# A change to a kernel

A Trainium2 kernel in raw Bass. Each change is traced through the code before it is run; then its result is given, and at the end why.

## The inputs

From the reference program:

~~~python
kernel_name = 'mk_seq_postln_d1_jaxref_r8_2b4ec6'
~~~

The reference program's inputs, by name, type and shape:

~~~text
L0_attn_hidden_states: float32 [8, 1024, 128]
L0_attn_q_w: float32 [1024, 128]
L0_attn_k_w: float32 [256, 128]
L0_attn_v_w: float32 [256, 128]
L0_attn_o_w: float32 [128, 1024]
L0_attn_dw_r: float32 [128, 1, 7]
L0_attn_pw_r: float32 [128, 128]
L0_attn_dw_i: float32 [128, 1, 7]
L0_attn_pw_i: float32 [128, 128]
L0_attn_gate_w: float32 [128, 128]
L0_attn_alpha_raw: float32 [1]
L0_ffn_centroid: float32 [8, 128]
L0_ffn_Wg: float32 [8, 128, 342]
L0_ffn_bg: float32 [8, 342]
L0_ffn_W1: float32 [8, 128, 342]
L0_ffn_b1: float32 [8, 342]
L0_ffn_W2: float32 [8, 342, 128]
L0_ffn_b2: float32 [8, 128]
~~~

## The kernel

This version passes the check below. Parts that the changes do not touch are left out, as marked.

~~~python
from contextlib import ExitStack
import numpy as np
import concourse.bass as bass
from concourse import mybir
P = 128
B, SEQ, D = 8, 1024, 128
C = 64
NC = SEQ // C
FR, FI = C // 2 + 1, C // 2
LOW = 4
HR, HI = FR - LOW, FI - LOW
KS = 7
NH, NKV, HD = 16, 4, 64
NHP = NH // 2
TB = SEQ // P
NT = B * TB
LT = NC * LOW
E, HF, TOPK = 8, 342, 2
HG = HF // 3
# ... lines 20 to 27 left out
WE = 4 * HF
# ... lines 29 to 44 left out
BIG = 3.0e38
# ... lines 46 to 52 left out
def constants():
    n = np.arange(C)
# ... lines 55 to 57 left out
        for f in range(FR):
            fwd[c * C + n, c * C + f] = np.cos(2 * np.pi * f * n / C)
        for f in range(1, FI):
            fwd[c * C + n, c * C + FR + f - 1] = -np.sin(2 * np.pi * f * n / C)
    parts["fwd"] = fwd
    high = np.zeros((P, P))
    for c in range(2):
        for f in range(LOW, FR):
            high[c * HR + f - LOW, c * C + n] = (2 if f < C // 2 else 1) / C * np.cos(2 * np.pi * f * n / C)
        for f in range(LOW, FI):
            high[C + c * HI + f - LOW, c * C + n] = -2 / C * np.sin(2 * np.pi * f * n / C)
        for f in range(LOW):
            high[C + 2 * HI + c * LOW + f, c * C + n] = (2 if f else 1) / C * np.cos(2 * np.pi * f * n / C)
            if f:
                high[2 * HR + c * (LOW - 1) + f - 1, c * C + n] = -2 / C * np.sin(2 * np.pi * f * n / C)
# ... lines 73 to 83 stand in the diff
    return [tuple(sorted((a, (a + d) % E))) for d in range(1, E // 2 + 1) for a in range(E if d < E // 2 else E // 2)]
def halves(a):
    words = np.zeros((P, a.shape[1] + a.shape[1] % 2), np.float32)
    words[:a.shape[0], :a.shape[1]] = a
    return np.ascontiguousarray((words.view(np.uint32) >> 16).astype(np.uint16)).view(np.float32)
def rows_of(a):
    out = np.zeros((P, a.shape[1]))
    out[:a.shape[0]] = a
    return out
def resident_constants():
    parts = {"ident": np.eye(P)}
    parts["rev"] = np.tile(E - np.arange(E), (P, 1))
    parts["part"] = np.arange(P)[:, None]
    cols, order = pair_columns(), pair_order()
    at = np.array([order.index(c) for c in cols])
# ... lines 99 to 107 left out
    first, end = np.full((64, P), BIG), np.full((64, P), -BIG)
    inc = np.zeros((64, E // 2))
    for h in range(2):
        r = slice(32 * h, 32 * h + NPAIR)
        first[r, 64 * h:64 * h + NT] = np.arange(NT) * P
        end[r, 64 * h:64 * h + NT] = np.arange(NT) * P + P
# ... lines 114 to 120 left out
    r = np.arange(BR)
    same, earlier = r[:, None] // CT == r[None, :] // CT, r[:, None] % CT < r[None, :] % CT
# ... lines 123 to 128 left out
    parts["mask"] = halves((r[:, None] % CT == np.arange(CT)[None, :]).astype(float))
    k = np.arange(P)
    half, tile = k // NT, k % NT
    parts["front"] = halves(((tile[:, None] < tile[None, :]) | ((tile[:, None] == tile[None, :]) & (half[:, None] < half[None, :]))).astype(float))
    parts["unit"] = halves(np.tile(np.arange(UPAD) + 1.0, (P, 1)))
    e = 4 * half[:, None] + np.arange(4)[None, :]
    parts["ulhs"] = halves(np.stack([np.tile(tile[:, None], (1, 4)), e, e - E], axis=2).reshape(P, 12).astype(float))
    parts["io4"] = halves(np.tile(np.repeat(np.arange(P), 4), (P, 1)).astype(float))
    parts["tiles"] = halves(np.tile(np.arange(NT), (P, 1)).astype(float))
    return parts
def packed(parts):
    cols, at = {}, 0
# ... lines 141 to 143 left out
    return np.concatenate(list(parts.values()), axis=1).astype(np.float32), cols
def program(nc, x, qw, kw, vw, ow, dwr, pwr, dwi, pwi, gw, alpha, cent, Wg, bg, W1, b1, W2, b2, cst1, cst2, out):
# ... lines 146 to 151 left out
    with ctx:
        def sb(name, shape, dt=F32):
            return ctx.enter_context(nc.sbuf_tensor(name, shape, dt))
        ps = ctx.enter_context(nc.psum_tensor("ps", [P, 8, 512], F32))
# ... lines 156 to 160 left out
        ident = con("ident")
        wts = sb("wts", [P, E, WE], F32R)
# ... lines 163 to 174 left out
        onesb = sb("onesb", [P, 1], BF16)
        xlast = sb("xlast", [P, TB, D])
        rows_out, rest_in, bias_out, last_out, w_early = (ctx.enter_context(nc.semaphore(k)) for k in ("rows_out", "rest_in", "bias_out", "last_out", "w_early"))
        phase1(nc, locals())
        phase2(nc, locals())
def phase1(nc, g):
    ps, cr, ident, wts = (g[k] for k in ("ps", "cr", "ident", "wts"))
    lg, sq, cn, rows_t, x_t, c1 = (g[k] for k in ("lg", "sq", "cn", "rows_t", "x_t", "c1"))
    rows_out, rest_in, bias_out, last_out, w_early, xlast = (g[k] for k in ("rows_out", "rest_in", "bias_out", "last_out", "w_early", "xlast"))
    ctx = ExitStack()
    with ctx:
        def sb(name, shape, dt=F32):
            return ctx.enter_context(nc.sbuf_tensor(name, shape, dt))
        def sem(name):
# ... lines 189 to 196 stand in the diff
        owT = sb("owT", [P, NKV, 2, D])
        pwT = sb("pwT", [P, 3, D])
        cT = sb("cT", [P, C])
        cT2 = sb("cT2", [P, E])
        ones = sb("ones", [P, P])
        dw = sb("dw", [P, 2, KS])
        al = sb("al", [P, 1])
        alz = sb("alz", [P, 1])
        araw = sb("araw", [P, 1])
        xt = sb("xt", [P, TB, D])
        xres = sb("xres", [P, TB, D])
        x1s = sb("x1s", [P, TB, D])
        XF = sb("XF", [P, NC, C])
        XR, XI = XF[:, :, 0:FR], XF[:, :, FR:C]
        XL = sb("XL", [P, 2, 2, LT])
        YR = sb("YR", [P, NC, HR])
        YI = sb("YI", [P, NC, HI])
        G = sb("G", [P, 2, TB, C])
        QB = sb("QB", [P, 2, NHP, LT])
        kT = sb("kT", [P, NKV, 2, LT])
        VB = sb("VB", [P, 2, NKV, 2, HD])
        xln = sb("xln", [P, 2, LT])
# ... lines 219 to 225 stand in the diff
        PT = sb("PT", [P, 2, NKV, P])
        OT = sb("OT", [P, NKV, 2, 2, LT])
        VT = sb("VT", [P, TB, 2, C])
        Vs = sb("Vs", [P, TB, D])
        x1T = sb("x1T", [P, TB, P])
        bn = sb("bn", [P, TB, 6])
        mv = sb("mv", [P, TB, 2])
        vh = sb("vh", [P, TB])
        y0 = sb("y0", [P, TB])
        ya = sb("ya", [P, TB])
        yb = sb("yb", [P, TB])
        c15 = sb("c15", [P, TB])
        c0 = sb("c0", [P, TB])
        cm = sb("cm", [P, TB])
# ... lines 240 to 245 left out
        braw = sb("braw", [E, 2 * HF])
        bhi = sb("bhi", [E, 2 * HF], F32R)
        blo = sb("blo", [E, 2 * HF], F32R)
        parts = nc.dram_tensor("bias_parts", (2, E, 2 * HF), F32).ap()
        st = sb("st", [P, 2 * HF])
        stl = sb("stl", [P, 2 * HF])
        w2 = g["w2s"][:, :, :].rearrange("p e (k d) -> p e k d", k=3)
        raw = VT[:, :, :, :].rearrange("p a i b -> p (a i b)")
        raw2 = Vs[:, :, :].rearrange("p a b -> p (a b)")
        raw3 = x1T[:, :, :].rearrange("p a b -> p (a b)")
        s = {k: sem("p1_" + k) for k in (
            "const_in", "ct_zero", "top_two", "last_seed", "last_x1", "last_root", "last_rstd", "sqrt_early", "bias_in", "bias_split", "raw_in", "raw3_in", "x_in", "xres_in", "w_in", "prep_mm", "prep_cp", "prep_cst", "prep_al", "dw_in",
            "dft_done", "proj_done", "s_done", "pt_done", "ot_done", "a_done", "vt_done", "pw_done",
            "z_done", "t_done", "r_done", "mean_done",
            "xr_ev", "q_ev", "k_ev", "v_ev", "gelu_done", "pt_ev", "ot_ev", "exp_done", "vs_ev", "gate_done", "tan_done",
            "x1t_ev", "whi_done", "wsub_done", "xln_ev", "w2_in",
            "xl_done", "conv", "conv_done", "max_done", "sub_done", "sum_done", "rec_done", "al_done", "vg_done", "zs_done",
            "bn_done", "bn_seen", "mv_done", "seed_done", "x1_done", "lg_ev", "sq_done", "wlo_done",
# ... lines 264 to 270 stand in the diff
        for j in range(8):
            preps.append((raw2[:, j * P:(j + 1) * P], P))
        for j in range(8):
            preps.append((kvr[0:E if j == 7 else P, j, :], E if j == 7 else P))
        def steps(eng, step, tail):
            step(0, True, False, False)
            step(1, True, True, False)
            step(2, True, True, True)
            with eng.Fori(3, B) as s_:
                step(s_, True, True, True)
            tail()
        block = ctx.enter_context(nc.Block())
# ... lines 283 to 292 stand in the diff
            sp.dma_start(kvr[:, 5, :], g["pwi"]).then_inc(s["raw3_in"], 16)
            sp.dma_start(kvr[:, 6, :], g["gw"]).then_inc(s["raw3_in"], 16)
            sp.dma_start(kvr[0:E, 7, :], g["cent"]).then_inc(s["raw3_in"], 16)
            def step(t, X, Y, T):
                if X:
                    sp.wait_ge(s["dft_done"], 2 * t)
                    sp.dma_start(xt[:, :, :], x_t[bass.ds(t, 1), :, :, :].rearrange("b p j d -> p (b j) d")).then_inc(s["x_in"], 16)
                    e = bass.ds(t, 1)
                    sp.dma_start(w2[0:HG, e, :, :].rearrange("p a k d -> p (a k) d"), g["W2"][e, :, :].rearrange("a (k p) d -> p (a k) d", p=HG)).then_inc(s["w2_in"], 16)
                    sp.dma_start(w2[HG:HG + 1, e, 0, :].rearrange("p a d -> p (a d)"), g["b2"][e, :]).then_inc(s["w2_in"], 16)
                    if Y:
                        sp.wait_ge(s["whi_done"], t)
                        sp.wait_ge(s["wlo_done"], t)
                    sp.dma_start(st[:, 0:HF], g["Wg"][e, :, :].rearrange("a d h -> d (a h)")).then_inc(s["w_in"], 16)
                    sp.dma_start(st[:, HF:2 * HF], g["W1"][e, :, :].rearrange("a d h -> d (a h)")).then_inc(s["w_in"], 16)
                    for w, a in enumerate((g["Wg"], g["W1"])):
                        last = a[e, D - 1:D, :].rearrange("a d h -> (a d) h").broadcast_to((P, HF))
                        sp.dma_start(stl[:, w * HF:(w + 1) * HF], last).then_inc(s["w_in"], 16)
                if X and not Y:
                    sp.dma_start(cr[:, g["c2"]["gblk"][0]:], g["cst2"][:, g["c2"]["gblk"][0]:]).then_inc(rest_in, 16)
                    sp.dma_start(braw[:, 0:HF], g["bg"]).then_inc(s["bias_in"], 16)
                    sp.dma_start(braw[:, HF:], g["b1"]).then_inc(s["bias_in"], 16)
                if T:
                    sp.wait_ge(s["x1_done"], TB * (t - 1))
                    sp.dma_start(rows_t[bass.ds(t - 2, 1), :, :, 0:D].rearrange("b p j d -> p (b j) d"), x1s[:, :, :]).then_inc(rows_out, 16)
                if Y:
                    if T:
                        sp.wait_ge(s["x1_done"], TB * (t - 1))
                    sp.dma_start(xres[:, :, :], x_t[bass.ds(t - 1, 1), :, :, :].rearrange("b p j d -> p (b j) d")).then_inc(s["xres_in"], 16)
            def tail():
                sp.wait_ge(s["x1_done"], TB * (B - 1))
                sp.dma_start(rows_t[B - 2][:, :, 0:D], x1s[:, :, :]).then_inc(rows_out, 16)
                sp.wait_ge(s["whi_done"], B)
                sp.wait_ge(s["wlo_done"], B)
                for k, part in enumerate((bhi, blo)):
                    sp.wait_ge(s["bias_split"], k + 1)
                    sp.dma_start(parts[k], part[:, :].bitcast(F32)).then_inc(bias_out, 16)
                sp.wait_ge(bias_out, 32)
                for k in range(2):
                    sp.dma_start(wts[D - 1:D, :, 2 * k * HF:2 * (k + 1) * HF].bitcast(F32), parts[k:k + 1]).then_inc(bias_out, 16)
                sp.wait_ge(s["last_x1"], TB)
                sp.dma_start(rows_t[B - 1][:, :, 0:D], xlast[:, :, :]).then_inc(last_out, 16)
            steps(sp, step, tail)
            sp.wait_ge(rows_out, 16 * (B - 1))
            sp.wait_ge(rest_in, 16)
            sp.wait_ge(s["w2_in"], 32 * B)
# ... lines 339 to 345 stand in the diff
                pe.transpose(ps[0:P, i // 4, i % 4 * P:i % 4 * P + r], a, ident[0:r, 0:r]).then_inc(s["prep_mm"], 1)
            pe.wait_ge(s["prep_cp"], 10)
            pe.wait_ge(s["prep_cst"], 3)
            pe.matmul(ps[:, 6, 0:E], ones[:, :], cT2[:, :], start=True, stop=True)
            pe.matmul(ps[:, 6, E:2 * E], ones[:, :], cT[:, 0:E], start=True, stop=True).then_inc(s["prep_mm"], 1)
            pe.wait_ge(s["prep_cp"], 11)
            def step(t, X, Y, T):
                def turned(h):
                    pe.wait_ge(s["x1t_ev"], 2 * (t - 2) + h)
                    for j in range(4):
                        mm = pe.transpose(ps[:, 7, j * P:(j + 1) * P], x1s[:, 4 * h + j, :], ident)
                    mm.then_inc(s["t_done"], 1)
                if Y:
# ... lines 359 to 368 stand in the diff
                    if T:
                        pe.wait_ge(s["vg_done"], 2 * (t - 1))
                    for h in range(2):
                        for j in range(4):
                            mm = pe.matmul(ps[:, h, j * P:(j + 1) * P], xt[:, 4 * h + j, :], fwd, start=True, stop=True)
                        mm.then_inc(s["dft_done"], 1)
                if Y:
                    pe.wait_ge(s["v_ev"], 2 * t)
                    for i in range(2):
                        pe.wait_ge(s["pt_ev"], 2 * (t - 1) + i + 1)
                        for k in range(NKV):
                            mm = pe.matmul(ps[:, 2 + i, k * P:(k + 1) * P], VB[:, i, k, :, :].rearrange("p a e -> p (a e)"),
                                           PT[:, i, k, :], start=True, stop=True)
                        mm.then_inc(s["ot_done"], 1)
                if X:
                    pe.wait_ge(s["xl_done"], 4 * (t + 1))
                    if Y:
                        pe.wait_ge(s["sub_done"], 2 * t)
                    for n in range(NHP):
# ... lines 388 to 391 left out
                    if Y:
                        pe.wait_ge(s["tan_done"], t)
                    for k in range(NKV):
# ... lines 395 to 403 left out
                if Y:
                    pe.wait_ge(s["gelu_done"], 2 * t)
                    if X:
                        pe.wait_ge(s["xr_ev"], 2 * (t + 1))
                    for h in range(2):
                        for i in range(2):
                            mm = pe.matmul(ps[:, h, i * 4 * C:(i + 1) * 4 * C], pwT[:, i, :],
                                           G[:, i, 4 * h:4 * h + 4, :].rearrange("p j f -> p (j f)"), start=True, stop=True)
                        mm.then_inc(s["pw_done"], 1)
                    if X:
                        pe.wait_ge(s["k_ev"], t + 1)
                    pe.wait_ge(s["ot_ev"], 2 * t)
                    for n in range(2 * NKV):
                        mm = pe.matmul(ps[:, 6, 0:P], owT[:, n // 2, n % 2, :], OT[:, n // 2, n % 2, :, :].rearrange("p i t -> p (i t)"),
                                       start=(n == 0), stop=(n == 2 * NKV - 1))
                    mm.then_inc(s["a_done"], 1)
# ... lines 420 to 433 stand in the diff
                    pe.wait_ge(s["x1_done"], TB * (t - 1))
                    turned(0)
                if Y:
                    pe.wait_ge(s["al_done"], t)
                    for h in range(2):
                        pe.wait_ge(s["vg_done"], 2 * (t - 1) + h + 1)
                        for j in range(4):
                            mm = pe.transpose(ps[:, 2 + h, j * P:(j + 1) * P], VT[:, 4 * h + j, :, :].rearrange("p i f -> p (i f)"), ident)
                        mm.then_inc(s["vt_done"], 1)
                if T:
                    turned(1)
                if X:
                    pe.matmul(ps[:, 6, P:P + NC], pwT[:, 2, :], XL[:, 0, 0, 0:LT:LOW], start=True, stop=True).then_inc(s["mean_done"], 1)
                if Y:
                    for h in range(2):
                        pe.wait_ge(s["vs_ev"], 2 * (t - 1) + h + 1)
                        pe.matmul(ps[:, 2 + h, :], inv, Vs[:, 4 * h:4 * h + 4, :].rearrange("p j d -> p (j d)"),
                                  start=True, stop=True).then_inc(s["z_done"], 1)
                if T:
                    if Y and X and isinstance(t, int):
                        pe.wait_ge(s["ct_zero"], 1)
                    pe.wait_ge(s["x1t_ev"], 2 * (t - 1))
                    for j in range(TB):
                        mm = pe.matmul(ps[:, 7, j * C:(j + 1) * C], x1T[:, j, :], cT[:, :], start=True, stop=True)
                    mm.then_inc(s["r_done"], 1)
# ... lines 459 to 467 stand in the diff
                    pe.wait_ge(s["pt_ev"], 2 * (B - 1) + i + 1)
                    for k in range(NKV):
                        mm = pe.matmul(ps[:, 2 + i, k * P:(k + 1) * P], VB[:, i, k, :, :].rearrange("p a e -> p (a e)"),
                                       PT[:, i, k, :], start=True, stop=True)
                    mm.then_inc(s["ot_done"], 1)
                pe.wait_ge(s["gelu_done"], 2 * B)
                for h in range(2):
                    for i in range(2):
                        mm = pe.matmul(ps[:, h, i * 4 * C:(i + 1) * 4 * C], pwT[:, i, :],
                                       G[:, i, 4 * h:4 * h + 4, :].rearrange("p j f -> p (j f)"), start=True, stop=True)
                    mm.then_inc(s["pw_done"], 1)
                pe.wait_ge(s["ot_ev"], 2 * B)
                for n in range(2 * NKV):
                    mm = pe.matmul(ps[:, 6, 0:P], owT[:, n // 2, n % 2, :], OT[:, n // 2, n % 2, :, :].rearrange("p i t -> p (i t)"),
                                   start=(n == 0), stop=(n == 2 * NKV - 1))
                mm.then_inc(s["a_done"], 1)
                pe.wait_ge(s["al_done"], B)
                for h in range(2):
                    pe.wait_ge(s["vg_done"], 2 * (B - 1) + h + 1)
                    for j in range(4):
                        mm = pe.transpose(ps[:, 2 + h, j * P:(j + 1) * P], VT[:, 4 * h + j, :, :].rearrange("p i f -> p (i f)"), ident)
# ... lines 489 to 496 left out
                for h in range(2):
                    for j in range(4):
                        mm = pe.transpose(ps[:, (7, 5)[h], j * P:(j + 1) * P], x1s[:, 4 * h + j, :], ident)
                    mm.then_inc(s["t_done"], 1)
                for h in range(2):
                    pe.wait_ge(s["zs_done"], 2 * (B - 1) + h + 1)
                    for j in range(4):
                        mm = pe.transpose(ps[:, h, j * P:(j + 1) * P], xt[:, 4 * h + j, :], ident)
# ... lines 505 to 516 left out
        def _(act):
# ... lines 518 to 534 left out
            for d in range(2):
                nc.scalar.activation(kwT[:, :, d, :], ps[:, 4, 0:256].rearrange("p (k e) -> p k e", k=NKV), ACT.Copy).then_inc(s["prep_cp"], 1)
# ... lines 537 to 542 left out
            def step(t, X, Y, T):
# ... lines 544 to 547 left out
                def gelu(b, i, first):
                    y, n = ((YR, HR), (YI, HI))[i]
                    act.wait_ge(s["conv_done"], 2 * b + i + 1)
# ... lines 551 to 553 left out
                if Y:
                    for i in range(2):
                        act.wait_ge(s["pt_done"], 2 * (t - 1) + i + 1)
# ... lines 557 to 559 left out
                if X:
                    for h in range(2):
                        act.wait_ge(s["dft_done"], 2 * t + h + 1)
                        act.wait_ge(s["conv_done"], 2 * t)
                        nc.scalar.activation(XF[:, 8 * h:8 * h + 8, :].rearrange("p c f -> p (c f)"), ps[:, h, :], ACT.Copy).then_inc(s["xr_ev"], 1)
                if Y:
                    gelu(t - 1, 1, not T)
                    for i in range(2):
# ... lines 568 to 570 left out
                        nc.scalar.activation(OT[:, :, :, i, :], ps[:, 2 + i, :].rearrange("p (k h t) -> p k h t", k=NKV, h=2),
                                             ACT.Copy).then_inc(s["ot_ev"], 1)
                if X:
                    if Y:
                        act.wait_ge(s["s_done"], 2 * t)
                    else:
                        act.wait_ge(s["prep_cst"], 3)
                    for r in range(2):
                        act.wait_ge(s["proj_done"], 4 * t + r + 1)
                        nc.scalar.activation(QB[:, :, 4 * r:4 * r + 4, :].rearrange("p i n t -> p n i t"),
# ... lines 581 to 583 left out
                    nc.scalar.activation(kT[:, :, :, :].rearrange("p k i t -> p (k i t)"), ps[:, 6, :], ACT.Copy).then_inc(s["k_ev"], 1)
                if X:
                    act.wait_ge(s["proj_done"], 4 * t + 4)
                    for d in range(2):
                        q0 = d * HD
                        nc.scalar.activation(VB[q0:q0 + HD, :, :, d, :], ps[q0:q0 + HD, 7, :].rearrange("p (i k e) -> p i k e", i=2, k=NKV),
# ... lines 590 to 596 left out
                if X:
                    act.wait_ge(s["wsub_done"], t + 1)
                    e = bass.ds(t, 1)
                    nc.scalar.activation(wts[:, e, 0:2 * HF].rearrange("p a h -> p (a h)"), st[:, 0:2 * HF], ACT.Copy).then_inc(s["whi_done"], 1)
                def softmax(i):
                    act.wait_ge(s["sub_done"], 2 * t + i + 1)
                    nc.scalar.activation(Sb[:, i, :, :], Sb[:, i, :, :], ACT.Exp, scale=1.0 / 8).then_inc(s["exp_done"], 1)
# ... lines 604 to 607 left out
                if Y:
# ... lines 609 to 617 left out
                if X:
                    gelu(t, 0, not Y)
                if X:
                    act.wait_ge(s["mean_done"], t + 1)
                    nc.scalar.activation(gtan[:, :], ps[:, 6, P:P + NC], ACT.Tanh, scale=0.5 / C).then_inc(s["tan_done"], 1)
                    act.wait_ge(s["tan_done"], t + 1)
                    if Y:
# ... lines 625 to 627 left out
                    if Y:
# ... lines 629 to 632 left out
            def tail():
                for i in range(2):
                    act.wait_ge(s["pt_done"], 2 * (B - 1) + i + 1)
                    act.wait_ge(s["ot_done"], 2 * (B - 1))
                    nc.scalar.activation(PT[:, i, :, :].rearrange("p k m -> p (k m)"), ps[:, 2 + i, :], ACT.Copy).then_inc(s["pt_ev"], 1)
                act.wait_ge(s["conv_done"], 2 * B)
                act.wait_ge(s["pw_done"], 2 * (B - 1))
                nc.scalar.activation(G[:, 1, :, 0:2 * HI], YI[:, :, :].rearrange("p (j c) f -> p j (c f)", c=2), ACT.Gelu).then_inc(s["gelu_done"], 1)
                for i in range(2):
                    act.wait_ge(s["ot_done"], 2 * (B - 1) + i + 1)
                    act.wait_ge(s["a_done"], B - 1)
                    nc.scalar.activation(OT[:, :, :, i, :], ps[:, 2 + i, :].rearrange("p (k h t) -> p k h t", k=NKV, h=2),
# ... lines 645 to 660 left out
                    act.wait_ge(s["z_done"], 2 * B)
                    nc.scalar.activation(Vs[:, 4 * h:4 * h + 4, :].rearrange("p j d -> p (j d)"), ps[:, h, :], ACT.Copy).then_inc(s["x1t_ev"], 1)
                act.wait_ge(w_early, 1)
                for m, root in ((g["m1"], g["s1"]), (g["m2"], g["s2"])):
                    nc.scalar.activation(root[:, 0:EARLY * CT], m[:, 0:EARLY * CT], ACT.Sqrt).then_inc(s["sqrt_early"], 1)
                act.wait_ge(s["last_rstd"], 1)
                for j in range(TB):
                    nc.scalar.activation(xlast[:, j, :], xt[:, j, :], ACT.Identity, bias=nl[:, j:j + 1], scale=yl[:, j:j + 1]).then_inc(s["last_x1"], 1)
            steps(act, step, tail)
        @block.vector
        def _(dve):
            v = nc.vector
            v.memset(ones[:, :], 1.0).then_inc(s["prep_cst"], 1)
            v.memset(cT[:, E:C], 0.0).then_inc(s["ct_zero"], 1)
            v.memset(VB[:, :, :, :, :], 0.0).then_inc(s["prep_cst"], 1)
# ... lines 676 to 683 stand in the diff
            v.memset(VT[:, :, :, :], 0.0).then_inc(s["prep_cst"], 1)
            dve.wait_ge(s["prep_cst"], 7)
            def conv(t, i, first, taps):
                y, x, n, off = ((YR, XR, HR, LOW), (YI, XI, HI, LOW - 1))[i]
                for k in taps:
                    m = n - k
                    src = x[:, :, off:off + m]
                    w = dw[:, i, KS - 1 - k:KS - k]
                    if k == 0:
                        if not first:
                            dve.wait_ge(s["gelu_done"], 2 * t - 1 + i)
                        v.tensor_scalar(y[:, :, :], src, w, None, ALU.mult).then_inc(s["conv"], 1)
                    else:
                        dve.wait_ge(s["conv"], 14 * t + 7 * i + k)
                        ins = v.scalar_tensor_tensor(out=y[:, :, k:n], in0=src, scalar=w, in1=y[:, :, k:n], op0=ALU.mult, op1=ALU.add)
                        ins.then_inc(s["conv"], 1)
                if KS - 1 in taps:
                    dve.wait_ge(s["conv"], 14 * t + 7 * i + 7)
                    dve.sem_inc(s["conv_done"], 1)
            def logits(t):
                dve.wait_ge(s["r_done"], t - 1)
                v.tensor_copy(lg[:, bass.ds((t - 2) * TB, TB), :], ps[:, 7, :].rearrange("p (j c) -> p j c", j=TB)[:, :, 0:E]).then_inc(s["lg_ev"], 1)
# ... lines 706 to 717 left out
            def step(t, X, Y, T):
                if X:
                    if Y:
# ... lines 721 to 724 left out
                    for d in range(2):
                        for i in range(2):
                            ins = v.tensor_copy(XL[:, i, d, :].rearrange("p (c f) -> p c f", f=LOW)[:, :, i:LOW],
                                                (XR, XI)[i][:, :, 0:LOW - i]).then_inc(s["xl_done"], 1)
# ... lines 729 to 731 left out
                if X:
                    conv(t, 0, not Y, range(KS))
                if Y:
# ... lines 735 to 737 left out
                    for h in range(2):
                        dve.wait_ge(s["pw_done"], 2 * (t - 1) + h + 1)
                        for i, n in enumerate((HR, HI)):
                            ins = v.tensor_tensor(VT[:, 4 * h:4 * h + 4, i, 0:2 * n].rearrange("p j (c f) -> p j c f", c=2),
                                                  ps[:, h, i * 4 * C:(i + 1) * 4 * C].rearrange("p (j m) -> p j m", j=4)[:, :, 0:2 * n].rearrange("p j (c f) -> p j c f", c=2),
                                                  gate[:, 8 * h:8 * h + 8].rearrange("p (j c) -> p j c", c=2).unsqueeze(3).broadcast_to((P, 4, 2, n)), ALU.mult)
                        ins.then_inc(s["vg_done"], 1)
                if X:
                    conv(t, 1, not Y, range(0, 2))
                if Y:
                    dve.wait_ge(s["a_done"], t)
                    dve.wait_ge(s["xln_ev"], t)
                    for i, (first, n) in enumerate(((2 * HI, LOW), (2 * HR, LOW - 1))):
                        ins = v.scalar_tensor_tensor(out=VT[:, :, 1 - i, first:C].rearrange("p j (c f) -> p j c f", c=2),
                                                     in0=ps[:, 6, i * LT:(i + 1) * LT].rearrange("p (j c f) -> p j c f", c=2, f=LOW)[:, :, :, LOW - n:LOW],
                                                     scalar=al[:, 0:1],
                                                     in1=xln[:, i, :].rearrange("p (j c f) -> p j c f", c=2, f=LOW)[:, :, :, LOW - n:LOW],
                                                     op0=ALU.mult, op1=ALU.subtract)
                    ins.then_inc(s["al_done"], 1)
                def scores(i):
                    dve.wait_ge(s["s_done"], 2 * t + i + 1)
                    sc = ps[:, 4 + i, :].rearrange("p (n k) -> p n k", n=NHP)
                    v.tensor_reduce(mx[:, i, :], sc, AX, ALU.max).then_inc(s["max_done"], 1)
                    dve.wait_ge(s["max_done"], 2 * t + i + 1)
                    if Y:
                        dve.wait_ge(s["pn_done"], 2 * t)
                    v.tensor_tensor(Sb[:, i, :, :], sc, mx[:, i, :].unsqueeze(2).broadcast_to((P, NHP, LT)), ALU.subtract).then_inc(s["sub_done"], 1)
                if X:
                    scores(0)
                    conv(t, 1, not Y, range(2, 3))
                    scores(1)
                    conv(t, 1, not Y, range(3, 4))
                if X:
                    for i in range(2):
                        dve.wait_ge(s["exp_done"], 2 * t + i + 1)
                        v.tensor_reduce(sm[:, i, :], Sb[:, i, :, :], AX, ALU.add).then_inc(s["sum_done"], 1)
                        dve.wait_ge(s["sum_done"], 2 * t + i + 1)
                        v.reciprocal(rs[:, i, :], sm[:, i, :]).then_inc(s["rec_done"], 1)
                        if i == 0:
                            conv(t, 1, not Y, range(4, 5))
                if Y:
# ... lines 779 to 785 left out
                if X:
                    conv(t, 1, not Y, range(5, KS))
                if Y:
# ... lines 789 to 797 left out
            def tail():
# ... lines 799 to 801 left out
                for h in range(2):
                    dve.wait_ge(s["pw_done"], 2 * (B - 1) + h + 1)
                    for i, n in enumerate((HR, HI)):
                        ins = v.tensor_tensor(VT[:, 4 * h:4 * h + 4, i, 0:2 * n].rearrange("p j (c f) -> p j c f", c=2),
                                              ps[:, h, i * 4 * C:(i + 1) * 4 * C].rearrange("p (j m) -> p j m", j=4)[:, :, 0:2 * n].rearrange("p j (c f) -> p j c f", c=2),
                                              gate[:, 8 * h:8 * h + 8].rearrange("p (j c) -> p j c", c=2).unsqueeze(3).broadcast_to((P, 4, 2, n)), ALU.mult)
# ... lines 808 to 810 left out
                for i, (first, n) in enumerate(((2 * HI, LOW), (2 * HR, LOW - 1))):
                    ins = v.scalar_tensor_tensor(out=VT[:, :, 1 - i, first:C].rearrange("p j (c f) -> p j c f", c=2),
                                                 in0=ps[:, 6, i * LT:(i + 1) * LT].rearrange("p (j c f) -> p j c f", c=2, f=LOW)[:, :, :, LOW - n:LOW],
                                                 scalar=al[:, 0:1],
                                                 in1=xln[:, i, :].rearrange("p (j c f) -> p j c f", c=2, f=LOW)[:, :, :, LOW - n:LOW],
                                                 op0=ALU.mult, op1=ALU.subtract)
# ... lines 817 to 842 left out
                link(v.tensor_tensor(last, ps[:, 6, 0:TB * E].rearrange("p (j e) -> p j e", j=TB), yl[:, :].unsqueeze(2).broadcast_to((P, TB, E)), ALU.mult))
# ... lines 844 to 846 left out
        def _(pool):
            v = nc.gpsimd
            v.memset(g["onesb"][:, :], 1.0)
            v.memset(g["zb"][:, :], 0.0)
            v.memset(c0[:, :], 0.0)
            v.memset(cm[:, :], -0.5)
            v.memset(c128[:, :], float(D))
            v.memset(c15[:, :], 1.5).then_inc(s["c15_done"], 1)
            pool.wait_ge(s["c15_done"], 1)
            def squares(t):
                pool.wait_ge(s["rstd_done"], t)
                v.tensor_tensor(ya[:, :], y0[:, :], y0[:, :], ALU.mult).then_inc(s["newton"], 1)
                v.tensor_tensor(yb[:, :], mv[:, :, 1], c128[:, :], ALU.mult).then_inc(s["newton"], 1)
                pool.wait_ge(s["newton"], 8 * t)
                v.tensor_tensor(sq[:, bass.ds((t - 1) * TB, TB)], ya[:, :], yb[:, :], ALU.mult).then_inc(s["sq_done"], 1)
            def step(t, X, Y, T):
                if X:
                    pool.wait_ge(s["w_in"], 64 * (t + 1))
# ... lines 865 to 879 stand in the diff
                    pool.wait_ge(s["newton"], 8 * (t - 1) + 1)
                    v.tensor_tensor(ya[:, :], y0[:, :], y0[:, :], ALU.mult).then_inc(s["newton"], 1)
                    pool.wait_ge(s["newton"], 8 * (t - 1) + 2)
                    v.tensor_tensor(yb[:, :], ya[:, :], vh[:, :], ALU.mult).then_inc(s["newton"], 1)
                    pool.wait_ge(s["newton"], 8 * (t - 1) + 3)
                    v.tensor_tensor(yb[:, :], c15[:, :], yb[:, :], ALU.subtract).then_inc(s["newton"], 1)
                    pool.wait_ge(s["newton"], 8 * (t - 1) + 4)
                    v.tensor_tensor(y0[:, :], y0[:, :], yb[:, :], ALU.mult).then_inc(s["newton"], 1)
                    pool.wait_ge(s["newton"], 8 * (t - 1) + 5)
                    v.tensor_tensor(ya[:, :], mv[:, :, 0], y0[:, :], ALU.mult).then_inc(s["newton"], 1)
                    pool.wait_ge(s["newton"], 8 * (t - 1) + 6)
                    v.tensor_tensor(nmr[:, :], c0[:, :], ya[:, :], ALU.subtract).then_inc(s["rstd_done"], 1)
            def tail():
                squares(B - 1)
                pool.wait_ge(s["bias_in"], 32)
                v.tensor_copy(bhi[:, :], braw[:, :]).then_inc(s["bias_split"], 1)
                pool.wait_ge(s["bias_split"], 1)
                v.tensor_tensor(blo[:, :], braw[:, :], bhi[:, :].bitcast(F32), ALU.subtract).then_inc(s["bias_split"], 1)
# ... lines 898 to 904 left out
                v.tensor_tensor(ybl[:, :], c15[:, :], ybl[:, :], ALU.subtract).then_inc(s["last_root"], 1)
# ... lines 906 to 910 left out
                v.tensor_tensor(nl[:, :], c0[:, :], yal[:, :], ALU.subtract).then_inc(s["last_rstd"], 1)
                pool.wait_ge(s["last_rstd"], 1)
                v.tensor_tensor(nc8[:, :, :], nl[:, :].unsqueeze(2).broadcast_to((P, TB, E)), cn[:, 1, :].unsqueeze(1).broadcast_to((P, TB, E)), ALU.mult)\
# ... lines 914 to 919 left out
                v.tensor_tensor(g["df"][:, 0:EARLY * CT], g["s2"][:, 0:EARLY * CT], g["s1"][:, 0:EARLY * CT], ALU.subtract)
            steps(pool, step, tail)
def phase2(nc, g):
    with ExitStack() as ctx:
        xs = ctx.enter_context(nc.sbuf_tensor("xs", [P, NT, ROW], F32))
# ... lines 925 to 936 left out
def top_two(nc, g, lo, hi, link, second):
# ... lines 938 to 943 left out
    def over_e(a):
        return a[:, lo:hi].unsqueeze(2).broadcast_to((P, hi - lo, E))
    def over_t(a):
        return a.unsqueeze(1).broadcast_to((P, hi - lo, E))
    if second:
        link(v.scalar_tensor_tensor(out=part(dist), in0=part(oh1), scalar=-BIG, in1=part(dist), op0=ALU.mult, op1=ALU.add))
# ... lines 950 to 964 left out
    at = 0
# ... lines 966 to 971 left out
def route(nc, g):
    ps, lg, idx, steptab, xs, placed, tabled, weights_out, block, con, short = (
        g[k] for k in ("ps", "lg", "idx", "steptab", "xs", "placed", "tabled", "weights_out", "block", "con", "short"))
# ... lines 975 to 978 left out
    with ExitStack() as ctx:
        def sb(name, shape, dt=F32):
            return ctx.enter_context(nc.sbuf_tensor(name, shape, dt))
# ... lines 982 to 1019 left out
        def _(dve):
# ... lines 1021 to 1043 left out
            link(v.tensor_tensor(hl[:, :, 1], V, hl[:, :, 0], ALU.subtract))
            v.tensor_tensor(R[:, :, :, :, :].rearrange("p c b u t -> p (c b u) t"), hl[:, :, :].rearrange("p a u -> p (a u)").unsqueeze(2).broadcast_to((BR, 2 * NCH * BLK, CT)),
                            short("mask", BR).unsqueeze(1).broadcast_to((BR, 2 * NCH * BLK, CT)), ALU.mult).then_inc(s["split"], 1)
# ... lines 1047 to 1061 left out
            for c in range(4):
                part = slice(c * NQ // 4, (c + 1) * NQ // 4)
                def over_m(a, m):
                    return a.rearrange("p (c j) -> p c j", j=TQ)[:, part, :].unsqueeze(2).broadcast_to((P, NQ // 4, m, TQ))
                def over_c(m):
                    return io4[:, 0:m, :].unsqueeze(1).broadcast_to((P, NQ // 4, m, TQ))
# ... lines 1068 to 1070 left out
                v.tensor_tensor(hihot[:, part, 1, :, :], hieq[:, part, :, :], over_m(short("tiles"), NT), ALU.mult).then_inc(s["high_tile"], 1)
# ... lines 1072 to 1074 left out
                if c == 1:
                    dve.wait_ge(s["upto"], 1)
                    link(v.tensor_tensor(upos[:, :], upto, need[:, :], ALU.mult))
                    v.tensor_tensor(uhot[:, :, :], short("unit").unsqueeze(1).broadcast_to((P, 4, UPAD)), upos[:, :].unsqueeze(2).broadcast_to((P, 4, UPAD)),
# ... lines 1079 to 1127 left out
        def _(pool):
            v = nc.gpsimd
            def weights(k, lo, hi, done):
                def over_e(a):
                    return a[:, lo:hi].unsqueeze(2).broadcast_to((P, hi - lo, E))
# ... lines 1133 to 1140 left out
            v.tensor_tensor(df[:, TE:NT], s2[:, TE:NT], s1[:, TE:NT], ALU.subtract).then_inc(s["difference"], 1)
# ... lines 1142 to 1151 left out
        def _(pe):
# ... lines 1153 to 1180 left out
            for c in range(EARLY):
                pe.matmul(Vc[:, c + 1:NCH, :], short("across", BR), cntb[:, c, :].unsqueeze(1).broadcast_to((BR, NCH - 1 - c, BLK)), start=False, stop=False)
# ... lines 1183 to 1193 left out
            for b in range(BLK):
                mm = pe.matmul(Vc[:, :, b], con("gblk", NPAIR)[:, b * BR:(b + 1) * BR], tot[0:NPAIR, 1:2].broadcast_to((NPAIR, NCH)), start=False, stop=(b == BLK - 1))
# ... lines 1196 to 1218 left out
            for e in range(4):
                pe.matmul(upto, short("front"), need[:, e:e + 1].broadcast_to((P, 4)), start=(e == 0), stop=False)
                mm = pe.matmul(upto[:, e:4], short("eye"), need[:, e:e + 1].broadcast_to((P, 4 - e)), start=False, stop=(e == 3))
# ... lines 1222 to 1230 left out
            for _ in range(2):
                pe.matmul(ps[:, 7, :], con("ident"), g["cr"][:, 0:512], start=True, stop=True)
# ... lines 1233 to 1244 left out
def experts(nc, g):
    ps, ident, idx, steptab, rows, out, wts, xs, gat, placed, tabled, prep, block = (
        g[k] for k in ("ps", "ident", "idx", "steptab", "rows_dram", "out", "wts", "xs", "gat", "placed", "tabled", "prep", "block"))
# ... lines 1248 to 1254 left out
    with ExitStack() as ctx:
        def sb(name, shape, dt=F32):
            return ctx.enter_context(nc.sbuf_tensor(name, shape, dt))
        xT = sb("xT", [P, NT * P])
        sg = sb("sg", [P, 2, HF])
        h = sb("h", [P, 2, 2, HF])
# ... lines 1261 to 1269 left out
        wflat = wts[:, :, :].rearrange("p e w -> p (e w)")
# ... lines 1271 to 1287 left out
        def _(pool):
            v = nc.gpsimd
            def gather(k):
                if k >= GATS:
                    pool.wait_ge(gat[k % GATS], 16 * (k // GATS))
                v.indirect_dma_start(xs[:, k, 0:RD], None, rows, bass.IndirectOffsetOnAxis(idx[:, k:k + 1], 0)).then_inc(gat[k % GATS], 16)
            def scatter(k):
                pool.wait_ge(s["ys_done"], k + 1)
                v.indirect_dma_start(out_rows, bass.IndirectOffsetOnAxis(idx[:, k:k + 1], 0), xs[:, k, 0:D], None).then_inc(s["scattered"], 16)
# ... lines 1297 to 1303 left out
            for t in range(-1, LAST + 1):
# ... lines 1305 to 1307 left out
                if 0 <= i < ITER:
                    off = offsets(mybir.EngineType.Pool, i, 0, [XTOP] * 2)
                    for u in range(units(i)):
                        pool.wait_ge(s["xh_done"], 2 * i + u + 1)
                        v.tensor_tensor(xl[0:D - 1, i % 2, u, :], xT[0:D - 1, bass.ds(off[u], P)],
                                        xh[0:D - 1, i % 2, u, :].bitcast(F32), ALU.subtract).then_inc(s["xl_done"], 1)
# ... lines 1314 to 1323 left out
        def _(pe):
            def up(t, w, w1):
                for u in range(units(t)):
                    if w == 0:
                        pe.wait_ge(s["xh_done"], 2 * t + u + 1)
                    for k, (a, b) in enumerate(((xh, 0), (xh, 2 * HF), (xl, 0))):
                        if w == 0 and k == 2:
                            pe.wait_ge(s["xl_done"], 2 * t + u + 1)
                        mm = pe.matmul(ps[:, 2 * w + u, 0:HF], a[:, t % 2, u, :], wflat[:, bass.ds(w1[u] + (b + w * HF), HF)],
                                       start=(k == 0), stop=(k == 2))
                return mm
            def turn_in(k):
                if 1 <= k <= NT:
                    pe.wait_ge(s["xT_done"], k)
                if k < NT:
                    pe.wait_ge(gat[k % GATS], 16 * (k // GATS + 1))
                    pe.transpose(turned_at(k), xs[:, k, 0:D], ident).then_inc(s["t_done"], 1)
            def turn(t):
                for u in range(units(t)):
                    for k in range(3):
                        mm = pe.transpose(ps[0:HG, 4 + u, k * P:(k + 1) * P], h[:, t % 2, u, k * HG:(k + 1) * HG], ident)
                return mm
            def down(t, w1):
                if 0 < t < ITER - 1:
                    pe.wait_ge(s["acc_done"], 2 * t)
                for u in range(units(t)):
                    for k in range(3):
                        n = HG + 1 if k == 0 else HG
                        mm = pe.matmul(ps[:, low(t) + u, 0:D], hT[0:n, t % 2, u, k, :],
                                       w2flat[0:n, bass.ds(w1[2 + u] + k * D, D)], start=(k == 0), stop=(k == 2))
# ... lines 1354 to 1389 left out
        def _(act):
# ... lines 1391 to 1397 left out
            for t in range(-TAHEAD, LAST + 1):
# ... lines 1399 to 1403 left out
                if 0 <= i < ITER:
# ... lines 1405 to 1408 left out
                    for u in range(units(i)):
                        nc.scalar.activation(xh[0:D - 1, i % 2, u, :], xT[0:D - 1, bass.ds(off[u], P)], ACT.Copy).then_inc(s["xh_done"], 1)
# ... lines 1411 to 1415 left out
                if 0 <= t < ITER:
# ... lines 1417 to 1419 left out
                    nc.scalar.activation(sg[:, 0:units(t), :], ps[:, 0:units(t), 0:HF], ACT.Silu).then_inc(s["sg_done"], 1)
# ... lines 1421 to 1438 left out
        def _(dve):
# ... lines 1440 to 1488 left out
            for t in range(LAST + 1):
                c = t - 2
                if 0 <= t < ITER:
                    dve.wait_ge(s["sg_done"], t + 1)
                    dve.wait_ge(s["a_done"], t + 1)
                    v.tensor_tensor(h[:, t % 2, 0:units(t), :], ps[:, 2:2 + units(t), 0:HF], sg[:, 0:units(t), :], ALU.mult).then_inc(s["h_done"], 1)
# ... lines 1495 to 1498 left out
                if c >= 0:
                    for u in range(units(c)):
# ... lines 1501 to 1503 left out
                        row = xsflat[:, bass.ds(off[u], D)]
                        v.scalar_tensor_tensor(out=row, in0=ps[:, low(c) + u, 0:D], scalar=xsflat[:, bass.ds(off[2 + u], 1)], in1=row,
# ... lines 1506 to 1520 left out
    out, at = [], [0, 0]
# ... lines 1522 to 1550 left out
~~~

## The check

Each version is built for the chip and then run in the instruction-level simulator with its race detector on. The run must end, and the outputs must be finite and agree with the reference within bounds. A version can fail by a data race, a semaphore race, a deadlock, NaN or inf, wrong values, a read of memory that it has not written, or a refusal by the build. The simulator fills memory that was never written with NaN and refuses most reads of bytes that still belong to an earlier tile.

## Change 1, to the kernel above

~~~diff
--- before.py
+++ after.py
@@ -73,11 +73,11 @@
     parts["inv"] = high
     q = np.arange(P) % C // LOW
     mq = np.zeros((P, P))
-    mq[q, np.arange(P)] = 1
+    mq[q, np.arange(P)] = mq[HD + q, np.arange(P)] = 1
     parts["mq"] = mq
     mk = np.zeros((P, NHP, C))
     for c in range(NC):
-        mk[c, :, (c + 1) * LOW:] = -BIG
+        mk[c, :, (c + 1) * LOW:] = mk[HD + c, :, (c + 1) * LOW:] = -BIG
     parts["mk"] = mk.reshape(P, NHP * C)
     return parts
 def pair_columns():
@@ -189,8 +189,8 @@
             return ctx.enter_context(nc.semaphore(name))
         cs = sb("cs1", [P, g["n1"]])
         fwd, inv, mq, mk = (cs[:, c1[k][0]:c1[k][1]] for k in ("fwd", "inv", "mq", "mk"))
-        mqb = sb("mqb", [NC, P], BF16)
-        mkb = sb("mkb", [NC, 512], BF16)
+        mqb = sb("mqb", [HD + NC, P], BF16)
+        mkb = sb("mkb", [HD + NC, 512], BF16)
         qwT = sb("qwT", [P, NH * HD])
         kwT = sb("kwT", [P, NKV, 2, HD])
         vwT = sb("vwT", [P, NKV * HD])
@@ -219,7 +219,7 @@
         gate = sb("gate", [P, NC])
         gtan = sb("gtan", [P, NC])
         Sb = sb("Sb", [P, 2, NHP, LT])
-        Pb = sb("Pb", [P, 2, NHP, LT])
+        Pb = sb("Pb", [P, NHP, 2, LT])
         mx = sb("mx", [P, 2, NHP])
         sm = sb("sm", [P, 2, NHP])
         rs = sb("rs", [P, 2, NHP])
@@ -264,7 +264,6 @@
             "pn_done", "c15_done", "newton", "rstd_done")}
         preps = []
         qr = raw.rearrange("p (j d) -> p j d", j=8)
-        owr = raw2.rearrange("p (k h a e) -> p k h a e", k=NKV, a=2, h=2)
         kvr = raw3.rearrange("p (j d) -> p j d", j=8)
         for j in range(8):
             preps.append((qr[:, j, :], P))
@@ -283,10 +282,7 @@
         @block.sync
         def _(sp):
             sp.dma_start(qr, g["qw"].rearrange("(j p) d -> p j d", p=P)).then_inc(s["raw_in"], 16)
-            for h in range(2):
-                for a in range(2):
-                    sp.dma_start(owr[:, :, h, a, :], g["ow"].rearrange("o (k a h e) -> a h o k e", k=NKV, a=2, h=2)[a, h])\
-                      .then_inc(s["raw_in"], 16)
+            sp.dma_start(raw2, g["ow"]).then_inc(s["raw_in"], 16)
             sp.dma_start(kvr[:, 0:2, :], g["kw"].rearrange("(j p) d -> p j d", p=P)).then_inc(s["raw3_in"], 16)
             sp.dma_start(kvr[:, 2:4, :], g["vw"].rearrange("(j p) d -> p j d", p=P)).then_inc(s["raw3_in"], 16)
             sp.dma_start(kvr[:, 4, :], g["pwr"]).then_inc(s["raw3_in"], 16)
@@ -339,7 +335,7 @@
         @block.tensor
         def _(pe):
             pe.wait_ge(s["const_in"], 32)
-            pe.wait_ge(s["raw_in"], 80)
+            pe.wait_ge(s["raw_in"], 32)
             for i, (a, r) in enumerate(preps):
                 if i == 16:
                     pe.wait_ge(s["raw3_in"], 96)
@@ -359,10 +355,9 @@
                     if T:
                         pe.wait_ge(s["zs_done"], 2 * (t - 1))
                     for i in range(2):
-                        pe.wait_ge(s["pn_done"], 2 * (t - 1) + i + 1)
+                        pe.wait_ge(s["pn_done"], 2 * t)
                         for k in range(NKV):
-                            mm = pe.transpose(ps[:, 2 + i, k * P:(k + 1) * P],
-                                              Pb[:, i, 2 * k:2 * k + 2, :].rearrange("p a k -> p (a k)"), ident)
+                            mm = pe.transpose(ps[:, 2 + i, k * P:(k + 1) * P], Pb[:, i * NKV + k, :, :].rearrange("p h k -> p (h k)"), ident)
                         mm.then_inc(s["pt_done"], 1)
                 if X:
                     pe.wait_ge(s["x_in"], 16 * (t + 1))
@@ -420,14 +415,15 @@
                 if X:
                     pe.wait_ge(s["k_ev"], t + 1)
                     pe.wait_ge(s["q_ev"], 2 * (t + 1))
-                    for i in range(2):
-                        pe.matmul(ps[:, 4 + i, :], mqb[:, :], mkb[:, :], start=True, stop=False)
-                        for n in range(NHP):
-                            for h in range(2):
-                                q0 = h * HD
-                                mm = pe.matmul(ps[q0:q0 + HD, 4 + i, n * LT:(n + 1) * LT], QB[q0:q0 + HD, i, n, :],
-                                               kT[q0:q0 + HD, n // 2, i, :], start=False, stop=(n == NHP - 1))
-                        mm.then_inc(s["s_done"], 1)
+                    for h in range(2):
+                        pe.matmul(ps[:, 4 + h, :], mqb[h * HD:h * HD + NC, :], mkb[h * HD:h * HD + NC, :], start=True, stop=False)
+                    for n in range(2 * NKV):
+                        i, k = n // NKV, n % NKV
+                        for h in range(2):
+                            mm = pe.matmul(ps[:, 4 + h, n * LT:(n + 1) * LT], QB[h * HD:(h + 1) * HD, i, 2 * k:2 * k + 2, :].rearrange("p n t -> p (n t)"),
+                                           kT[h * HD:(h + 1) * HD, k, i, :], start=False, stop=(n == 2 * NKV - 1))
+                            if n == 2 * NKV - 1:
+                                mm.then_inc(s["s_done"], 1)
                 if T:
                     pe.wait_ge(s["v_ev"], 2 * (t + 1) if X else 2 * B)
                     pe.wait_ge(s["lg_ev"], t - 2)
@@ -459,9 +455,9 @@
             def tail():
                 pe.wait_ge(s["zs_done"], 2 * (B - 1))
                 for i in range(2):
-                    pe.wait_ge(s["pn_done"], 2 * (B - 1) + i + 1)
+                    pe.wait_ge(s["pn_done"], 2 * B)
                     for k in range(NKV):
-                        mm = pe.transpose(ps[:, 2 + i, k * P:(k + 1) * P], Pb[:, i, 2 * k:2 * k + 2, :].rearrange("p a k -> p (a k)"), ident)
+                        mm = pe.transpose(ps[:, 2 + i, k * P:(k + 1) * P], Pb[:, i * NKV + k, :, :].rearrange("p h k -> p (h k)"), ident)
                     mm.then_inc(s["pt_done"], 1)
                 pe.wait_ge(s["v_ev"], 2 * B)
                 for i in range(2):
@@ -676,8 +672,8 @@
             v.memset(G[:, :, :, :], 0.0).then_inc(s["prep_cst"], 1)
             v.memset(XL[:, :, :, :], 0.0).then_inc(s["prep_cst"], 1)
             dve.wait_ge(s["const_in"], 32)
-            v.tensor_copy(mqb[:, :], mq[0:NC, :]).then_inc(s["prep_cst"], 1)
-            v.tensor_copy(mkb[:, :], mk[0:NC, :]).then_inc(s["prep_cst"], 1)
+            v.tensor_copy(mqb[:, :], mq[0:HD + NC, :]).then_inc(s["prep_cst"], 1)
+            v.tensor_copy(mkb[:, :], mk[0:HD + NC, :]).then_inc(s["prep_cst"], 1)
             dve.wait_ge(s["prep_al"], 2)
             dve.wait_ge(s["prep_cst"], 6)
             dve.wait_ge(s["prep_cp"], 11)
@@ -865,15 +861,16 @@
                     v.tensor_tensor(st[:, 0:2 * HF], st[:, 0:2 * HF], stl[:, :], ALU.subtract).then_inc(s["wsub_done"], 1)
                     if T:
                         squares(t - 1)
+                    for i in range(2):
+                        pool.wait_ge(s["rec_done"], 2 * t + i + 1)
+                        if Y:
+                            pool.wait_ge(s["pt_done"], 2 * t)
+                        v.tensor_tensor(Pb[:, :, i, :], Sb[:, i, :, :], rs[:, i, :].unsqueeze(2).broadcast_to((P, NHP, LT)), ALU.mult).then_inc(s["pn_done"], 1)
+                    pool.wait_ge(s["conv_done"], 2 * t + 2)
                     pool.wait_ge(s["whi_done"], t + 1)
                     e = bass.ds(t, 1)
                     v.tensor_tensor(wts[:, e, 2 * HF:4 * HF].rearrange("p a h -> p (a h)"), st[:, 0:2 * HF],
                                     wts[:, e, 0:2 * HF].rearrange("p a h -> p (a h)").bitcast(F32), ALU.subtract).then_inc(s["wlo_done"], 1)
-                    for i in range(2):
-                        pool.wait_ge(s["rec_done"], 2 * t + i + 1)
-                        if Y:
-                            pool.wait_ge(s["pt_done"], 2 * t)
-                        v.tensor_tensor(Pb[:, i, :, :], Sb[:, i, :, :], rs[:, i, :].unsqueeze(2).broadcast_to((P, NHP, LT)), ALU.mult).then_inc(s["pn_done"], 1)
                 if Y:
                     pool.wait_ge(s["seed_done"], 2 * t)
                     v.tensor_tensor(y0[:, :], ve[:, :], cm[:, :], ALU.pow).then_inc(s["newton"], 1)
~~~

### Trace

1. Hunks in order.
- Constants: `mq` and `mk` gain a copy of rows 0–15 at rows 64–79.
- `mqb`, `mkb` grow from 16 to 80 partitions.
- `Pb` becomes `[P, NHP, 2, LT]`.
- `owr` goes. Five `raw_in` DMAs become two, and the PE wait goes from 80 to 32.
- PE transposes read `Pb[:, i*NKV+k]` after `pn_done >= 2t`; the tail uses 2B.
- Scores: bank 4+h instead of 4+i, and the stationary operand is 128 columns wide.
- DVE copies take 80 partitions.
- Pool writes `Pb` before the low weight part, with a new `conv_done >= 2t+2` wait between them.

2. Constants. `q = p % 64 // 4` is 0..15, so `HD + q` is 64..79. `mk[HD+c, :, (c+1)*4:]` gives the same causal mask; c=15 is an empty slice. The slices 0:16 and 64:80 enter separate matmuls, so -3e38 is added once per masked score. A doubled mask would overflow, but each bank receives exactly one mask matmul. The 80-partition copies start at partition 0 on both sides. Bytes per partition do not change, because the free sizes of `mqb`, `mkb` and `Pb` are equal to the old ones.

3. Are `mqb` and `mkb` written before PE reads them? DVE executes `dve.wait_ge(s["prep_cst"], 7)` after both copies and before any `xl_done`. PE waits `xl_done >= 4(t+1)` before the projections, so the scores come after.

4. Old head meaning. `QB` partition is (h,e) and its index n is the head pair, with `kT` head n//2. The head is 4k+2a+h with n=2k+a. The new matmul takes `QB[h half, i, 2k:2k+2, :]`, 2×64 contiguous columns, giving output rows (a,t). Its moving operand is `kT[h half, k, i, :]`, on the same partitions. Output columns are n*64 with n=4i+k: 0..63 at n=0, 256..319 at n=4, 448..511 at n=7. All stay inside one bank. The mask depends only on p%64 and the key, so it suits rows (a,t) as well as the old (h,t).

5. Could row tiles collide in PSUM? The Trainium skill's PSUM page forbids different row tiles writing one bank at once. Row group 0–63 writes only bank 4 and row group 64–127 only bank 5. The mask for h=0 uses rows starting at 0 and the mask for h=1 rows starting at 64, in the same two banks. The first QK matmul of each half overlaps its own mask's rows. K=64 at partition 64 and K=16 at 64 start at legal row positions; M=128 starts at PSUM partition 0. No two disjoint row tiles share a bank.

6. Accumulation. `start=True` mask matmuls cover 128 rows × 512 columns of bank 4 and then bank 5. Each later matmul has `start=False` and adds on set bits. No second start falls in either bank before its reads. The two open groups are in different banks.

7. `s_done`: at n=7 the h=0 matmul increments, then the h=1 matmul. At t=0 the values are 1 (bank 4 complete) and 2 (bank 5 complete). `scores(0)` waits 1 and reads bank 4 while PE may still write bank 5. `scores(1)` waits 2. At t=3 they are 7 and 8, at t=7 15 and 16. The skill states that matmuls complete in program order, so the first increment does cover bank 4. ACT's rewrite of `QB` and then `kT` waits `s_done >= 2t`, which covers both halves of the previous trip. PE reuse of banks still waits `sub_done >= 2t`.

8. `Pb`. Sb[:, h, n, :] has partition (a,t). Pool writes `Pb[:, :, i, :]` with i now meaning h: shape [P,8,64] with step 128 on both sides' logical shape, legal SBUF operands. Transposing `Pb[:, i*4+k]` gives rows (h,key), columns (a,t). Each transpose needs both pool writes: t=1 waits `pn_done` 2, t=3 waits 6, the tail waits 16. Pool's trip total is 2(t+1), so these are reachable. Pool's next write waits `pt_done >= 2t`, both transposes of the previous item. At t=1 that is 2, issued by PE at the start of step 1 after `pn_done` 2 from step 0. No cycle.

9. Is `Sb` protected? DVE's `pn_done >= 2t` before writing `Sb` is unchanged and covers both halves, and also the pool reads of `rs`.

10. PV. `VB` is block diagonal in d, with V on both partition halves. Output rows become (h,e), columns (a,t). The evacuation `p (k h t)` places them at `OT[(h,e), k, a, i, t]`. The output projection then needs `owT[(h,e), k, a]`. `ow` has columns "(k a h e)", so straight `raw2[:, j*128:...]` gives j=(k,a) with inner (h,e): after transposition exactly that. The old `owr` order (k,h,a,e) matched the old `OT` order. The layouts agree at both ends. The `owT` evacuation is left out, but the preps list keeps its order and sizes.

11. `raw_in`: two DMAs at 16 give 32, so waiting for 32 means both landed in full. The destination is 128×1024, as is `ow`. Any other waiter of this semaphore would be in left-out lines; none is printed.

12. Pool reorder. Can `rec_done` wait on `wlo_done`? At t=0: pool's `wsub_done` 1 → ACT `whi_done` 1 → exp → DVE `rec_done` 1, 2 → pool `Pb`. Then `conv_done >= 2`; DVE posts 1 after conv(0,0) and 2 after conv(0,1) taps 5–6. Nothing printed there waits on this trip's `wlo_done`; its only printed waiter is SP, at step t+1. At t=3 the wait is 8 and DVE reaches 8 at the end of its conv.

13. Does DVE's conv end depend on pool's later work? Before taps 5–6 stand left-out lines 779–785, whose waits cannot be read. Residual chain: SP loads `xres` for item t-1 in step t after `wlo_done >= t`, i.e. pool step t-1. Pool's `wlo` in step t-1 waits for `conv_done` 2t, from DVE step t-1. `x1_done >= TB(t-1)` likewise concerns item t-2, whose rstd pool makes in step t-1 after `wlo`. On Pool both of these chains reach back one trip, to step t-1. `seed_done` is waited after `conv_done`; in DVE order a seed before or after the conv end serves either way. A DVE wait for this trip's rstd ahead of the conv end would close a cycle, and no printed line has it.

14. Data around the moved `wlo`: it reads `st` and `wts[e, 0:2HF]` after `whi_done >= t+1`; SP overwrites `st` only after both `whi_done` and `wlo_done`. Neither condition moved. The `newton` counts in `squares` and the root steps keep their order: squares precedes `Pb`, the root comes after.

15. Weighing. The riskiest access is the transpose of `Pb[:, i*NKV+k]`, which mixes two pool writes; `pe.wait_ge(s["pn_done"], 2 * t)` closes it. The head permutation closes at the straight `ow` load. The remaining exposure is a hang through `conv_done` and lines 779–785, for which nothing printed speaks. A pass is forecast.

Verdict before the run: it passes the check (chance of passing: 86 in 100).

### Result

The version passed the check. It also gave the right result on a Trainium2 chip.

## Why change 1 passed

A near version failed with a data race:

~~~text
PsumBankConflict: PSUM bank conflict (core 0): PE WRITE(ps) and the earlier PE WRITE(ps) both use PSUM bank 4, partitions 0-31, and nothing orders them: the earlier instruction is PE instruction #51 and engine PE is only synchronized with PE instructions through #46. PSUM collision: two Tensor Engine matmuls from different row tiles (stationary operands at SBUF partitions 0 and 64, tiling mode 64x128) write the same PSUM bank quadrant (partitions 0-127 and 0-127) without ordering. The PE array runs different row tiles of one tiling mode concurrently; on trn2 this is NRT error 1004 (PSUM_COLLISION) at 4 or more fp32 columns per matmul and silently wrong sums at 1-2 columns.
[cut]
~~~

From that version to this one:

~~~diff
--- before.py
+++ after.py
@@ -220,5 +220,5 @@
         gtan = sb("gtan", [P, NC])
         Sb = sb("Sb", [P, 2, NHP, LT])
-        Pb = sb("Pb", [P, 2, NHP, LT])
+        Pb = sb("Pb", [P, NHP, 2, LT])
         mx = sb("mx", [P, 2, NHP])
         sm = sb("sm", [P, 2, NHP])
@@ -356,8 +356,7 @@
                         pe.wait_ge(s["zs_done"], 2 * (t - 1))
                     for i in range(2):
-                        pe.wait_ge(s["pn_done"], 2 * (t - 1) + i + 1)
+                        pe.wait_ge(s["pn_done"], 2 * t)
                         for k in range(NKV):
-                            mm = pe.transpose(ps[:, 2 + i, k * P:(k + 1) * P],
-                                              Pb[:, i, 2 * k:2 * k + 2, :].rearrange("p a k -> p (a k)"), ident)
+                            mm = pe.transpose(ps[:, 2 + i, k * P:(k + 1) * P], Pb[:, i * NKV + k, :, :].rearrange("p h k -> p (h k)"), ident)
                         mm.then_inc(s["pt_done"], 1)
                 if X:
@@ -417,14 +416,13 @@
                     pe.wait_ge(s["k_ev"], t + 1)
                     pe.wait_ge(s["q_ev"], 2 * (t + 1))
-                    for i in range(2):
-                        pe.matmul(ps[:, 4 + i, :], mqb[i * HD:i * HD + NC, :], mkb[i * HD:i * HD + NC, :], start=True, stop=False)
-                    for k in range(NKV):
-                        for u in range(2):
-                            for i in range(2):
-                                h = i ^ u
-                                mm = pe.matmul(ps[:, 4 + i, (2 * k + h) * LT:(2 * k + h + 1) * LT], QB[h * HD:(h + 1) * HD, i, 2 * k:2 * k + 2, :].rearrange("p n t -> p (n t)"),
-                                               kT[h * HD:(h + 1) * HD, k, i, :], start=False, stop=(k == NKV - 1 and u == 1))
-                                if k == NKV - 1 and u == 1:
-                                    mm.then_inc(s["s_done"], 1)
+                    for h in range(2):
+                        pe.matmul(ps[:, 4 + h, :], mqb[h * HD:h * HD + NC, :], mkb[h * HD:h * HD + NC, :], start=True, stop=False)
+                    for n in range(2 * NKV):
+                        i, k = n // NKV, n % NKV
+                        for h in range(2):
+                            mm = pe.matmul(ps[:, 4 + h, n * LT:(n + 1) * LT], QB[h * HD:(h + 1) * HD, i, 2 * k:2 * k + 2, :].rearrange("p n t -> p (n t)"),
+                                           kT[h * HD:(h + 1) * HD, k, i, :], start=False, stop=(n == 2 * NKV - 1))
+                            if n == 2 * NKV - 1:
+                                mm.then_inc(s["s_done"], 1)
                 if T:
                     pe.wait_ge(s["v_ev"], 2 * (t + 1) if X else 2 * B)
@@ -458,7 +456,7 @@
                 pe.wait_ge(s["zs_done"], 2 * (B - 1))
                 for i in range(2):
-                    pe.wait_ge(s["pn_done"], 2 * (B - 1) + i + 1)
+                    pe.wait_ge(s["pn_done"], 2 * B)
                     for k in range(NKV):
-                        mm = pe.transpose(ps[:, 2 + i, k * P:(k + 1) * P], Pb[:, i, 2 * k:2 * k + 2, :].rearrange("p a k -> p (a k)"), ident)
+                        mm = pe.transpose(ps[:, 2 + i, k * P:(k + 1) * P], Pb[:, i * NKV + k, :, :].rearrange("p h k -> p (h k)"), ident)
                     mm.then_inc(s["pt_done"], 1)
                 pe.wait_ge(s["v_ev"], 2 * B)
@@ -868,5 +866,5 @@
                         if Y:
                             pool.wait_ge(s["pt_done"], 2 * t)
-                        v.tensor_tensor(Pb[:, i, :, :], Sb[:, i, :, :], rs[:, i, :].unsqueeze(2).broadcast_to((P, NHP, LT)), ALU.mult).then_inc(s["pn_done"], 1)
+                        v.tensor_tensor(Pb[:, :, i, :], Sb[:, i, :, :], rs[:, i, :].unsqueeze(2).broadcast_to((P, NHP, LT)), ALU.mult).then_inc(s["pn_done"], 1)
                     pool.wait_ge(s["conv_done"], 2 * t + 2)
                     pool.wait_ge(s["whi_done"], t + 1)
~~~

The riskiest place is the score loop. It uses two row tiles of the PE array: `QB` and `kT` at partitions 0–63 for h=0 and 64–127 for h=1. The rule, from the PSUM page of the Trainium skill and from the message, is that different row tiles of one tiling mode must not write one bank quadrant at the same time. Here every write, mask included, goes to `ps[:, 4 + h, ...]`, so row tile 0 writes only bank 4 and row tile 64 only bank 5.

The near version wrote `ps[:, 4 + i, ...]` with `h = i ^ u`. For i=0, u=0 reads rows from 0 and u=1 reads rows from 64, both into bank 4. Alternating i changes the issue order and puts no wait between them. The message names bank 4, stationary operands at partitions 0 and 64, and mode 64x128; the pair is likely those two score matmuls. Their different columns do not help, since the bank is what collides.

Giving the bank to h changes what `Sb[:, i]` means: i there is now the head half. So `Pb` is stored as `[P, NHP, 2, LT]`, and `Pb[:, i * NKV + k, :, :]` joins both halves. Each transpose therefore needs both Pool writes, which `pe.wait_ge(s["pn_done"], 2 * t)` gives, with `2 * B` in the tail.

The trace in hindsight. The forecast was right. Step 5 decided it: one row tile per bank, masks included. Steps 7 and 8 close the completion counts and the `Pb` wait. Step 8 is false in "with step 128 on both sides' logical shape": over the head index, `Pb[:, :, i, :]` steps 2*64 = 128 elements, while `Sb[:, i, :, :]` steps 64. Steps 10, 11 and 13 leaned on left-out lines: the `owT` evacuation, other waiters of `raw_in`, and the DVE waits before the last conv taps. The pass settles that none of these broke the run in the simulator, and the chip result was right too.

To carry over. When matmuls on different row tiles of the PE array are interleaved, list the PSUM bank and quadrants each row tile writes, mask matmuls included, and check that unordered ones of one tiling mode never share a bank quadrant. If the bank index changes meaning, follow it through every buffer down to the wait on the joined halves.
